# A change to a kernel

A Trainium2 kernel in Tile for eight cores. Each change is traced through the code before it is run; then its result is given, and at the end why.

## The inputs

From the reference program:

~~~python
kernel_name = 'mk_seq_postln_d1_jaxref_r4_b59cee'
_drawn_inputs = setup_float32
def setup_float32(seed: int=0):
    np.random.seed(seed)
    _w = jnp.asarray
    def _L0_attn_setup():
        import jax, jax.numpy as jnp
        import numpy as np
        IN_FEATURES = 512
        HEAD_NUM = 64
        D = IN_FEATURES // HEAD_NUM
        SCALE = float(np.sqrt(D))
        key = jax.random.key(0)
        ks = jax.random.split(key, 9)
        F = IN_FEATURES
        x = jax.random.normal(ks[0], (4, 256, F), dtype=jnp.float32)
        w = lambda k: jax.random.normal(k, (F, F), dtype=jnp.float32) * 0.02
        b = lambda k: jax.random.normal(k, (F,), dtype=jnp.float32) * 0.01
        return {'x': x, 'Wq': w(ks[1]), 'bq': b(ks[2]), 'Wk': w(ks[3]), 'bk': b(ks[4]), 'Wv': w(ks[5]), 'bv': b(ks[6]), 'Wo': w(ks[7]), 'bo': b(ks[8])}
    _L0_attn_in = _L0_attn_setup()
    def _L0_ffn_setup():
        import jax, jax.numpy as jnp
        import numpy as np
        TOPK = 6
        CAP = 256
        ROUTE_SCALE = 1.0
        key = jax.random.key(0)
        k = jax.random.split(key, 6)
        B, T, C = (2, 512, 512)
        E, H, HS = (64, 64, 128)
        std = 0.01
        return {'x': jax.random.normal(k[0], (B, T, C), jnp.float32), 'w_gate': jax.random.normal(k[1], (C, E), jnp.float32) * std, 'w_shared_up': jax.random.normal(k[2], (C, 2 * HS), jnp.float32) * std, 'w_shared_down': jax.random.normal(k[3], (HS, C), jnp.float32) * std, 'w_up': jax.random.normal(k[4], (E, C, 2 * H), jnp.float32) * std, 'w_down': jax.random.normal(k[5], (E, H, C), jnp.float32) * std}
    _L0_ffn_in = _L0_ffn_setup()
    _d = {'L0_attn_x': _L0_attn_in['x'], 'L0_attn_Wq': _L0_attn_in['Wq'], 'L0_attn_bq': _L0_attn_in['bq'], 'L0_attn_Wk': _L0_attn_in['Wk'], 'L0_attn_bk': _L0_attn_in['bk'], 'L0_attn_Wv': _L0_attn_in['Wv'], 'L0_attn_bv': _L0_attn_in['bv'], 'L0_attn_Wo': _L0_attn_in['Wo'], 'L0_attn_bo': _L0_attn_in['bo'], 'L0_ffn_w_gate': _L0_ffn_in['w_gate'], 'L0_ffn_w_shared_up': _L0_ffn_in['w_shared_up'], 'L0_ffn_w_shared_down': _L0_ffn_in['w_shared_down'], 'L0_ffn_w_up': _L0_ffn_in['w_up'], 'L0_ffn_w_down': _L0_ffn_in['w_down']}
    _x0 = _d['L0_attn_x']
    _d['L0_attn_x'] = jax.random.normal(jax.random.fold_in(jax.random.key(0), 1), (1, 2048, 512), dtype=_x0.dtype)
    del _x0
    return _d
def setup_float32(seed=0):
    import zlib
    import numpy as np
    out = dict(_drawn_inputs(seed))
    spreads = {}
    factors = {'L0_attn_Wq': 8.0,
     'L0_attn_bq': 8.0,
     'L0_attn_Wk': 8.0,
     'L0_attn_bk': 8.0,
     'L0_attn_Wv': 7.693,
     'L0_attn_bv': 8.0,
     'L0_attn_Wo': 6.288,
     'L0_attn_bo': 5.907,
     'L0_ffn_w_gate': 8.0,
     'L0_ffn_w_shared_up': 8.0,
     'L0_ffn_w_shared_down': 8.0,
     'L0_ffn_w_up': 8.0,
     'L0_ffn_w_down': 8.0}
    for name, (base, spread) in spreads.items():
        noise = np.random.default_rng([zlib.crc32(name.encode()), seed]).standard_normal(out[name].shape)
        drawn = base * np.exp(spread * noise) if base else spread * noise
        out[name] = jnp.asarray(drawn.astype(out[name].dtype))
    for name, factor in factors.items():
        out[name] = (out[name] * factor).astype(out[name].dtype)
    return out
def setup_inputs():
    return {k: jnp.asarray(v).astype(jnp.bfloat16) for k, v in setup_float32(0).items()}
~~~

## The kernel

This version passes the check below. Parts that the changes do not touch are left out, as marked.

~~~python
import heapq
import numpy as np
import concourse.bass as bass
import concourse.tile as tile
from concourse import mybir
D = mybir.dt
ACT = mybir.ActivationFunctionType
ALU = mybir.AluOpType
AX = mybir.AxisListType
GROUPS = [list(range(8))]
PSUM = bass.MemoryType.PSUM
def input_shard_spec():
    c8 = ("core_a", "core_b", "hbm")
    return {
        "L0_attn_Wq": (None, c8),
        "L0_attn_Wk": (None, c8),
        "L0_attn_Wv": (None, c8),
        "L0_attn_bq": (c8,),
        "L0_attn_bk": (c8,),
        "L0_attn_bv": (c8,),
    }
class Task:
    def __init__(self, eng, dur, fn, deps, prio, acq, rel, lat):
        self.eng, self.dur, self.fn, self.prio = eng, dur, fn, prio
        self.deps = [d for d in deps if d is not None]
        self.acq, self.rel, self.lat = acq, rel, lat
        self.end = None
class Plan:
    SAME = {"DVE": 0.13, "ACT": 0.13, "PE": 0.0}
    def __init__(self, res):
        self.tasks = []
        self.res = {k: [0.0] * v for k, v in res.items()}
    def add(self, eng, dur, fn, deps=(), prio=0, acq=None, rel=(), lat=0.0):
        t = Task(eng, dur, fn, deps, prio, acq, rel, lat)
        self.tasks.append(t)
        return t
    def order(self):
        pending = list(self.tasks)
        free = {}
        out = []
        while pending:
            cand = {}
            for t in pending:
                if any(d.end is None for d in t.deps):
                    continue
                r = max([d.end + d.lat + (self.SAME.get(t.eng, 0.0) if d.eng == t.eng else 0.2) for d in t.deps], default=0.0)
                if t.acq is not None:
                    pool = self.res[t.acq]
                    if not pool:
                        continue
                    r = max(r, min(pool))
                cand.setdefault(t.eng, []).append((max(r, 0.0 if t.eng[0] == "*" else free.get(t.eng, 0.0)), t))
            best = None
            for eng, lst in cand.items():
                s0 = min(s for s, _ in lst)
                s, t = min(((s, t) for s, t in lst if s <= s0 + (0.25 if t.prio < 25 else 1e-9)), key=lambda p: p[1].prio)
                if best is None or s < best[0]:
                    best = (s, t)
            assert best is not None, "no runnable step"
            s, t = best
            if t.acq is not None:
                self.res[t.acq].remove(min(self.res[t.acq]))
            t.start, t.end = s, s + t.dur
            free[t.eng] = t.end
            for r in t.rel:
                self.res[r].append(t.end + 0.15)
            pending.remove(t)
            out.append(t)
        return out
def kernel(tc, ins, outs):
    nc = tc.nc
    x = ins["L0_attn_x"][0]
    out = outs[0][0]
    SC = float(1.0 / np.sqrt(8.0))
    ET = mybir.EngineType
    sel_np = np.zeros((64, 128), np.float32)
    for r in range(8):
        sel_np[r * 8 : r * 8 + r, :] = 1.0
    sel_dram = nc.inline_tensor(sel_np, name="sel_table")
    slot_np = np.tile(np.arange(32, dtype=np.float32)[None, :] - 200.0, (128, 1))
    slot_dram = nc.inline_tensor(slot_np, name="slot_table")
    from contextlib import ExitStack
    with ExitStack() as es:
        cp = es.enter_context(tc.tile_pool(name="const", bufs=1))
        ptp = es.enter_context(tc.tile_pool(name="ptp", bufs=7))
        sm = es.enter_context(tc.tile_pool(name="small", bufs=2))
        wk = es.enter_context(tc.tile_pool(name="work", bufs=1))
        psA = es.enter_context(tc.tile_pool(name="psA", bufs=2, space=PSUM))
        psB = es.enter_context(tc.tile_pool(name="psB", bufs=3, space=PSUM))
        psC = es.enter_context(tc.tile_pool(name="psC", bufs=1, space=PSUM))
        es.enter_context(tc.manual_schedule(engines={ET.PE, ET.Activation, ET.DVE}))
        def bank(dt=D.float32, shape=(128, 512)):
            return psB.tile(list(shape), dt, tag="bank", name="bank")
        def big():
            return psA.tile([128, 1024], D.float32, tag="big", name="big")
        def accb():
            return psC.tile([128, 512], D.float32, tag="acc", name="acc")
        P = Plan({"bank": 3, "big": 2, "acc": 1, "pt": 7, "or": 4, "xg": 4})
        xsrc = x.rearrange("(t p) f -> p t f", p=128)
        xn = []
        for c in range(8):
            t = wk.tile([128, 2, 512], D.bfloat16, tag="xn", bufs=8, name=f"xn{c}")
# ... lines 103 to 105 left out
        wqk = cp.tile([128, 4, 128], D.bfloat16, name="wqk")
        wv = cp.tile([128, 4, 64], D.bfloat16, name="wv")
        nc.scalar.dma_start(out=wqk[:, :, 64:128], in_=ins["L0_attn_Wq"].rearrange("(p k) n -> p k n", k=4))
        nc.scalar.dma_start(out=wqk[:, :, 0:64], in_=ins["L0_attn_Wk"].rearrange("(p k) n -> p k n", k=4))
        bqk_b = cp.tile([128, 1], D.bfloat16, name="bqk_b")
# ... lines 111 to 113 left out
        bv_c = cp.tile([128, 64], D.bfloat16, name="bv_c")
        nc.scalar.dma_start(out=bv_c[:], in_=ins["L0_attn_bv"].rearrange("(o n) -> o n", o=1).to_broadcast([128, 64]))
        bo_c = cp.tile([128, 512], D.bfloat16, name="bo_c")
        nc.scalar.dma_start(out=bo_c[:], in_=ins["L0_attn_bo"].rearrange("(o n) -> o n", o=1).to_broadcast([128, 512]))
        identb = cp.tile([128, 128], D.bfloat16, name="identb")
        nc.gpsimd.memset(identb[:], 1.0)
# ... lines 120 to 123 left out
        wsrc = cp.tile([128, 512], D.bfloat16, name="wsrc")
        nc.vector.memset(wsrc[:], 0.0)
        Q2 = wk.tile([128, 2048], D.float16, tag="Q2", name="Q2")
        K2 = wk.tile([128, 2048], D.float16, tag="K2", name="K2")
        KB = wk.tile([128, 2, 512], D.float16, tag="KB", name="KB")
        vaug = wk.tile([128, 16, 65], D.float16, name="vaug")
        nc.vector.memset(vaug[:, :, 64:65], 1.0)
        identf = cp.tile([128, 128], D.float32, name="identf")
        nc.gpsimd.tensor_copy(identf[:], identb[:])
        onesb = cp.tile([128, 128], D.bfloat16, name="onesb")
        nc.gpsimd.memset(onesb[:], 1.0)
        ltri = cp.tile([128, 128], D.bfloat16, name="ltri")
# ... lines 136 to 140 left out
        eps = cp.tile([128, 1], D.float32, name="eps")
        nc.gpsimd.memset(eps[:], 1e-5)
        zz = cp.tile([128, 64], D.float32, name="zz")
        nc.gpsimd.memset(zz[:], 0.0)
        magic = cp.tile([128, 1], D.float32, name="magic")
        nc.gpsimd.memset(magic[:], 1.5)
        bqk = cp.tile([128, 1], D.float32, name="bqk")
        bqs = cp.tile([128, 1], D.float32, name="bqs")
        G = {}
        T = {}
        def step(key, eng, dur, fn, deps=(), **kw):
            T[key] = P.add(eng, dur, fn, [T[d] for d in deps], **kw)
            return T[key]
        def pec(cols):
            return cols * 0.00051
        for c in range(8):
            step(("x", c), f"*x{c}", 3.0 + 0.8 * c, lambda: None)
        def bias_fn():
            nc.vector.tensor_copy(bqk[:], bqk_b[:])
            nc.vector.tensor_scalar_mul(bqs[:], bqk[:], SC)
# ... lines 161 to 164 left out
        KLP, VMP, VMB = 26, 20, "bank"
        EVS = {(0,0),(0,1),(1,0),(1,1),(2,0),(2,1),(3,0),(3,1)}
        def EVD(c, half):
            return (c, half) in EVS
        def tr_fn(c, half):
            if half == 0:
                xT[c] = wk.tile([128, 4, 512], D.bfloat16, tag="xT", bufs=4, name=f"xT{c}")
            pt = psA.tile([128, 2048], D.bfloat16, tag="big", name="big")
            for j in range(2):
                for kt in range(4):
                    nc.tensor.transpose(
                        pt[:, (j * 4 + kt) * 128 : (j * 4 + kt) * 128 + 128],
                        xn[2 * c + half][:, j, :].rearrange("p (a k) -> p k a", k=4)[:, kt, :],
                        identb[:],
                    )
            G["tr", c, half] = pt
        def ev_fn(c, half):
            dst = xT[c][:, :, half * 256 : half * 256 + 256].rearrange("p k (j a) -> p j k a", j=2)
            src = G["tr", c, half][:, 0:1024].rearrange("p (j k a) -> p j k a", j=2, k=4)
            if EVD(c, half):
                nc.vector.tensor_copy(dst, src)
            else:
                nc.scalar.copy(dst, src)
        def qk_fn(c):
            pq = G["qk", c] = bank()
            for kt in range(4):
                nc.tensor.matmul(pq[:], lhsT=wqk[:, kt, :], rhs=xT[c][:, kt, :], start=(kt == 0), stop=(kt == 3))
        def v_fn(c):
            pv = G["v", c] = bank() if VMB == "bank" else big()
            for j in range(4):
                for kt in range(4):
                    nc.tensor.matmul(
                        pv[:, j * 64 : j * 64 + 64],
                        lhsT=xT[c][:, kt, j * 128 : j * 128 + 128],
                        rhs=wv[:, kt, :],
                        start=(j == 0 and kt == 0),
                        stop=(j == 3 and kt == 3),
                        skip_group_check=True,
                    )
        def cs(c):
            return slice(512 * c, 512 * c + 512)
        def kev_fn(c):
            nc.scalar.activation(K2[0:64, cs(c)], G["qk", c][0:64, :], ACT.Identity, bias=bqk[0:64, :])
        def kb_fn(c):
            nc.gpsimd.tensor_copy(KB[64:128, c // 2, :], K2[0:64, cs(c)])
        def klo_fn(c):
            nc.vector.scalar_tensor_tensor(
                out=K2[64:128, cs(c)], in0=G["qk", c][0:64, :], scalar=bqk[0:64, :], in1=K2[0:64, cs(c)],
                op0=ALU.add, op1=ALU.subtract,
            )
        def one_fn(c):
            nc.gpsimd.memset(K2[96:97, cs(c)], 1.0)
        def qev_fn(c):
            nc.scalar.activation(Q2[64:128, cs(c)], G["qk", c][64:128, :], ACT.Identity, scale=SC, bias=bqs[64:128, :])
        def qd_fn(c):
            if c == 0:
                nc.vector.tensor_scalar(
                    out=Q2[0:64, cs(c)], in0=G["qk", c][64:128, :], scalar1=SC, scalar2=bqs[64:128, :],
                    op0=ALU.mult, op1=ALU.add,
                )
            else:
                nc.gpsimd.tensor_copy(Q2[0:64, cs(c)], Q2[64:128, cs(c)])
        def vev_fn(c):
            nc.scalar.copy(
                vaug[:, 4 * c : 4 * c + 4, 0:64], G["v", c][:, 0:256].rearrange("p (j f) -> p j f", j=4)
            )
        for c in range(4):
            for half in range(2):
                deps = [("x", 2 * c + half)]
                step(("tr", c, half), "PE", pec(1024), lambda c=c, h=half: tr_fn(c, h), deps, prio=10 + c, acq="big")
                on_dve = EVD(c, half)
                step(
                    ("ev", c, half), "DVE" if on_dve else "ACT", 0.6 if on_dve else 0.9,
                    lambda c=c, h=half: ev_fn(c, h), [("tr", c, half)], prio=10 + c, rel=["big"],
                )
            ev = [("ev", c, 0), ("ev", c, 1)]
# ... lines 241 to 243 left out
            if c == 0:
                step(("qd", c), "DVE", 0.6, lambda c=c: qd_fn(c), [("qev", c)], prio=10 + c)
            else:
                step(("qd", c), "POOL", 0.55, lambda c=c: qd_fn(c), [("qev", c)], prio=20 + c)
            step(
                ("klo", c), "DVE", 0.6, lambda c=c: klo_fn(c), [("kev", c), ("qd", c)], prio=KLP + c, rel=["bank"]
            )
            step(("one", c), "POOL", 0.3, lambda c=c: one_fn(c), [("klo", c)], prio=24 + c)
            if c % 2 == 1:
                step(("kb", c), "POOL", 0.55, lambda c=c: kb_fn(c), [("kev", c)], prio=19 + c)
        for c in range(4):
            ev = [("ev", c, 0), ("ev", c, 1)]
            step(("vm", c), "PE", 0.6, lambda c=c: v_fn(c), ev + ["wl", ("qk", 3)], prio=VMP + c, acq=VMB)
            step(("vev", c), "ACT", 0.3, lambda c=c: vev_fn(c), [("vm", c)], prio=VMP + c, rel=[VMB])
        def lw_fn():
            wo_b = wk.tile([128, 4, 512], D.bfloat16, tag="xT", bufs=4, name="wo_b")
            nc.sync.dma_start(out=wo_b[:], in_=ins["L0_attn_Wo"].rearrange("(k p) n -> p k n", p=128))
            wg_b = cp.tile([128, 4, 64], D.bfloat16, name="wg_b")
            nc.sync.dma_start(out=wg_b[:], in_=ins["L0_ffn_w_gate"].rearrange("(p k) n -> p k n", k=4))
            sel = cp.tile([8, 128], D.float32, name="sel")
            nc.sync.dma_start(out=sel[:], in_=sel_dram[bass.ds(pid * 8, 8), :])
            slotf = cp.tile([128, 32], D.float32, name="slotf")
            nc.sync.dma_start(out=slotf[:], in_=slot_dram[:, :])
            slotb = cp.tile([128, 32], D.bfloat16, name="slotb")
            nc.gpsimd.tensor_copy(slotb[:], slotf[:])
            G.update(slotb=slotb)
            xo = [cp.tile([128, 512], D.bfloat16, name=f"xo{h}") for h in range(2)]
            for h in range(2):
                nc.sync.dma_start(out=xo[h][:], in_=x[bass.ds(pid * 128 + h * 1024, 128), :])
            wsu = cp.tile([128, 4, 256], D.bfloat16, name="wsu")
            nc.sync.dma_start(out=wsu[:], in_=ins["L0_ffn_w_shared_up"].rearrange("(p k) n -> p k n", k=4))
            wsd = cp.tile([128, 512], D.bfloat16, name="wsd")
            nc.sync.dma_start(out=wsd[:], in_=ins["L0_ffn_w_shared_down"][:, :])
            wu, wd = [], []
            for g in range(8):
                t = cp.tile([128, 8, 4, 128], D.bfloat16, name=f"wu{g}")
# ... lines 280 to 283 left out
            for g in range(4):
                t = cp.tile([128, 8, 512], D.bfloat16, name=f"wd{g}")
# ... lines 286 to 290 left out
            wo = [wk.tile([128, 2, 512], D.float32r, tag="wo", bufs=2, name=f"wo{i}") for i in range(2)]
            for i in range(2):
                nc.gpsimd.tensor_copy(wo[i][:], wo_b[:, 2 * i : 2 * i + 2, :])
            wg = cp.tile([128, 4, 64], D.float32, name="wg")
            nc.gpsimd.tensor_copy(wg[:], wg_b[:])
            selb = cp.tile([8, 128], D.bfloat16, name="selb")
            nc.gpsimd.tensor_copy(selb[:], sel[:])
            xob = [cp.tile([128, 512], D.float32, name=f"xob{h}") for h in range(2)]
# ... lines 299 to 302 left out
        feats = [wk.tile([128, 8, 64], D.float32, tag="or", bufs=4, name=f"feats{h}") for h in range(2)]
        fr = [wk.tile([128, 8, 64], D.float32, tag="or", bufs=4, name=f"fr{h}") for h in range(2)]
        mx = cp.tile([128, 16, 2], D.float32, name="mx")
        P1E = 0
        CH = [(0, 2), (2, 3), (5, 3), (8, 3), (11, 3), (14, 2)]
        def p1_mm(j, u):
            ps = G["p1", j, u] = big()
            nc.tensor.matmul(
                ps[:, 0:512], lhsT=Q2[0:64, j * 128 : j * 128 + 128], rhs=K2[0:64, 1024 * u : 1024 * u + 512],
                start=True, stop=True,
            )
            nc.tensor.matmul(
                ps[:, 512:1024], lhsT=Q2[64:128, j * 128 : j * 128 + 128], rhs=KB[64:128, u, :],
                start=True, stop=True,
            )
        def p1_red(j, u):
            nc.vector.tensor_reduce(out=mx[:, j, u : u + 1], in_=G["p1", j, u][:], axis=AX.X, op=ALU.max)
# ... lines 320 to 326 left out
        def mr_red(c):
            j0, n = CH[c]
            G["m4", c] = sm.tile([128, 4], D.bfloat16, tag="m4", name="m4")
            nc.vector.tensor_reduce(out=G["m4", c][:, 0:n], in_=mx[:, j0 : j0 + n, :], axis=AX.X, op=ALU.max)
        def mr_tr(c):
            pm = G["pm", c] = bank(D.bfloat16, (128, 1024))
            for j in range(CH[c][1]):
                nc.tensor.transpose(pm[0:1, j * 128 : j * 128 + 128], G["m4", c][:, j : j + 1], identb[:])
        def mr_ev(c):
            j0, n = CH[c]
            nc.scalar.mul(Q2[96:97, j0 * 128 : (j0 + n) * 128], G["pm", c][0:1, 0 : n * 128], -1.0)
        def s_fn(c, tt):
            j0, n = CH[c]
            ps = G["s", c, tt] = bank()
            nc.tensor.matmul(
                ps[:, 0 : n * 128], lhsT=K2[:, tt * 128 : tt * 128 + 128],
                rhs=Q2[:, j0 * 128 : (j0 + n) * 128], start=True, stop=True,
            )
        def e_fn(c, tt):
            n = CH[c][1]
            pt = G["pt", c, tt] = ptp.tile([128, 384], D.float16, tag="pt", name="pt")
            nc.scalar.activation(pt[:, 0 : n * 128], G["s", c, tt][:, 0 : n * 128], ACT.Exp)
# ... lines 349 to 361 left out
        def n_fn(c):
            j0, n = CH[c]
            accv = G["acc", c][:, 0 : n * 65].rearrange("p (j f) -> p j f", j=n)
            rc = sm.tile([128, 4, 1], D.float32, tag="rc", name="rc")
            nc.vector.reciprocal(rc[:, 0:n], accv[:, :, 64:65])
            nc.vector.tensor_tensor(
                out=feats[c // 3][:, j0 % 8 : j0 % 8 + n, :],
                in0=accv[:, :, 0:64],
                in1=rc[:, 0:n].to_broadcast([128, n, 64]),
                op=ALU.mult,
            )
        def nb_fn(c):
            j0, n = CH[c]
            f = feats[c // 3][:, j0 % 8 : j0 % 8 + n, :]
            nc.gpsimd.tensor_tensor(out=f, in0=f, in1=bv_c[:].unsqueeze(1).to_broadcast([128, n, 64]), op=ALU.add)
# ... lines 377 to 400 left out
        def a2a_fn(h):
            with tc.collective(replica_groups=GROUPS, shared_outs=[fr[h][:]], sems=1) as cc:
                (r,) = cc.sems
                inc = cc.remote_dma_broadcast_einops(fr[h][:], feats[h][:], remote_sem=r, rearrange="R p S f -> S p R f")
                cc.wait_inc(r, inc, acquire=[fr[h][:]])
        for h in range(2):
            step(("a2a", h), "*cc", 3.0 + (2.0 if h == 0 else 0.5), lambda h=h: a2a_fn(h), [("nb", 3 * h + i) for i in range(3)])
        x1 = [cp.tile([128, 512], D.float32, name=f"x1_{h}") for h in range(2)]
        x1T = [cp.tile([128, 4, 128], D.bfloat16, name=f"x1T{h}") for h in range(2)]
        def pbank(h):
            return big() if h == 0 else bank()
        def pa_tr(h):
            pf = G["pf", h] = pbank(h)
            fv = fr[h][:].rearrange("p r f -> p (r f)")
            for kt in range(4):
                nc.tensor.transpose(pf[:, kt * 128 : kt * 128 + 128], fv[:, kt * 128 : kt * 128 + 128], identf[:])
        def pa_ev(h):
            G["fT", h] = sm.tile([128, 4, 128], D.float32r, tag="fx", bufs=1, name="fT")
            nc.scalar.copy(G["fT", h][:], G["pf", h][:, 0:512].rearrange("p (k a) -> p k a", k=4))
        def pa_wo(h):
            pw = G["pw", h] = pbank(h)
            for kt in range(4):
                nc.tensor.matmul(pw[:, 0:512], lhsT=G["fT", h][:, kt, :], rhs=G["wo"][kt // 2][:, kt % 2, :], start=(kt == 0), stop=(kt == 3))
        def pa_add(h):
            G["y", h] = sm.tile([128, 512], D.float32, tag="y", bufs=1, name="y")
            nc.vector.tensor_tensor(out=G["y", h][:], in0=G["pw", h][:, 0:512], in1=G["xo"][h][:], op=ALU.add)
        def ln_stats(key, src):
            st = sm.tile([128, 6], D.float32, tag="lnst", name="st")
            nc.vector.bn_stats(out=st[:], in_=src())
            G["mv", key] = sm.tile([128, 2], D.float32, tag="lnmv", name="mv")
            nc.vector.bn_aggr(out=G["mv", key][:], in_=st[:])
        def ln_newton(key):
            rs = G["rs", key] = sm.tile([128, 1], D.float32, tag="lnrs", name="rs")
            ve = G["ve", key] = sm.tile([128, 1], D.float32, tag="lnve", name="ve")
            nc.vector.tensor_scalar_add(ve[:], G["mv", key][:, 1:2], 1e-5)
            ri = rs[:].bitcast(D.int32)
            nc.vector.tensor_scalar(out=ri, in0=ve[:].bitcast(D.int32), scalar1=1, scalar2=None, op0=ALU.logical_shift_right)
            nc.vector.tensor_scalar(out=ri, in0=ri, scalar1=-1.0, scalar2=float(0x5F3759DF), op0=ALU.mult, op1=ALU.add)
        def ln_newton2(key):
            rs, ve = G["rs", key], G["ve", key]
            w = sm.tile([128, 1], D.float32, tag="lnw", name="w")
            for _ in range(3):
                nc.gpsimd.tensor_tensor(out=w[:], in0=rs[:], in1=rs[:], op=ALU.mult)
                nc.gpsimd.tensor_tensor(out=w[:], in0=w[:], in1=ve[:], op=ALU.mult)
                nc.gpsimd.tensor_scalar(out=w[:], in0=w[:], scalar1=-0.5, scalar2=1.5, op0=ALU.mult, op1=ALU.add)
                nc.gpsimd.tensor_tensor(out=rs[:], in0=rs[:], in1=w[:], op=ALU.mult)
        def ln_sqrt(key):
            G["sd", key] = sm.tile([128, 1], D.float32, tag="lnsd", name="sd")
            nc.scalar.activation(G["sd", key][:], G["mv", key][:, 1:2], ACT.Sqrt, bias=eps[:])
        def ln_recip(key):
            G["rs", key] = sm.tile([128, 1], D.float32, tag="lnrs", name="rs")
            nc.vector.reciprocal(G["rs", key][:], G["sd", key][:])
        def ln_norm(key, dst, src):
            nc.vector.tensor_scalar(
                out=dst, in0=src, scalar1=G["mv", key][:, 0:1], scalar2=G["rs", key][:],
                op0=ALU.subtract, op1=ALU.mult,
            )
        def pb_tr(h):
            px = G["px", h] = pbank(h)
            for kt in range(4):
                nc.tensor.transpose(
                    px[:, kt * 128 : kt * 128 + 128],
                    x1[h][:].rearrange("p (a k) -> p k a", k=4)[:, kt, :],
                    identf[:],
                )
        def pb_ev1(h):
            nc.scalar.copy(x1T[h][:], G["px", h][:, 0:512].rearrange("p (k a) -> p k a", k=4))
        def pb_ev2(h):
            G["xf", h] = sm.tile([128, 4, 128], D.float32, tag="fx", bufs=1, name="xf")
            nc.vector.tensor_copy(G["xf", h][:], G["px", h][:, 0:512].rearrange("p (k a) -> p k a", k=4))
        def pg_mm(h):
            pg = G["pg", h] = pbank(h)
            for kt in range(4):
                nc.tensor.matmul(
                    pg[:, 0:64], lhsT=G["xf", h][:, kt, :], rhs=G["wg"][:, kt, :], start=(kt == 0), stop=(kt == 3)
                )
        msk = [cp.tile([128, 64], D.bfloat16, name=f"msk{h}") for h in range(2)]
        wgt = [cp.tile([128, 64], D.float32, name=f"wgt{h}") for h in range(2)]
        cnt = [cp.tile([1, 64], D.bfloat16, name=f"cnt{h}") for h in range(2)]
        cntr = [cp.tile([8, 64], D.bfloat16, name=f"cntr{h}") for h in range(2)]
        def g_tanh(h):
            G["gs", h] = sm.tile([128, 64], D.float32, tag="gs", name="gs")
            nc.scalar.activation(G["gs", h][:], G["pg", h][:, 0:64], ACT.Tanh, scale=0.5)
        def g_top(h):
            s = G["gs", h]
            nc.vector.tensor_scalar(out=s[:], in0=s[:], scalar1=0.5, scalar2=0.5, op0=ALU.mult, op1=ALU.add)
            t8 = sm.tile([128, 8], D.float32, tag="t8", name="t8")
            nc.vector.max(out=t8[:], in_=s[:])
            gt = sm.tile([128, 64], D.float32, tag="ggt", name="ggt")
            ngt = sm.tile([128, 1], D.float32, tag="gngt", name="gngt")
            nc.vector.tensor_scalar(out=gt[:], in0=s[:], scalar1=t8[:, 5:6], scalar2=None, op0=ALU.is_gt)
            eq = sm.tile([128, 64], D.float32, tag="geq", name="geq")
            nc.vector.tensor_scalar(out=eq[:], in0=s[:], scalar1=t8[:, 5:6], scalar2=None, op0=ALU.is_equal)
            nc.vector.tensor_reduce(out=ngt[:], in_=gt[:], axis=AX.X, op=ALU.add)
            pre = sm.tile([128, 64], D.float32, tag="gpre", name="gpre")
# ... lines 496 to 503 left out
        def g_wgt(h):
            s = G["gs", h]
            ws = sm.tile([128, 1], D.float32, tag="gws", name="gws")
            nc.vector.tensor_tensor(out=s[:], in0=s[:], in1=msk[h][:], op=ALU.mult)
            nc.vector.tensor_reduce(out=ws[:], in_=s[:], axis=AX.X, op=ALU.add)
            nc.vector.reciprocal(ws[:], ws[:])
            nc.vector.tensor_scalar_mul(wgt[h][:], s[:], ws[:])
        def c_mm(h):
            G["pc", h] = pbank(h)
            nc.tensor.matmul(G["pc", h][0:1, 0:64], lhsT=onesb[:, 0:1], rhs=msk[h][:], start=True, stop=True)
        def c_ev(h):
            nc.scalar.copy(cnt[h][:], G["pc", h][0:1, 0:64])
        def c_ag(h):
            with tc.collective(replica_groups=GROUPS, shared_outs=[cntr[h][:]], sems=1) as cc:
                (r,) = cc.sems
                inc = cc.remote_dma_broadcast_einops(cntr[h][:], cnt[h][:], remote_sem=r, repeat="R p e -> S (R p) e")
                cc.wait_inc(r, inc, acquire=[cntr[h][:]])
        def g2_mm(h):
            pp = G["pp", h] = pbank(h)
            nc.tensor.matmul(pp[:, 0:64], lhsT=ltri[:], rhs=msk[h][:], start=True, stop=False)
            if h == 1:
                nc.tensor.matmul(pp[:, 0:64], lhsT=onesb[0:8, :], rhs=cntr[0][:], start=False, stop=False)
            nc.tensor.matmul(pp[:, 0:64], lhsT=G["selb"][:], rhs=cntr[h][:], start=False, stop=True)
        def grouped(t):
            return t[:].rearrange("p (Q b i) -> p Q i b", Q=8, b=2)
        def natural(t):
            return t.rearrange("p (Q i b) -> p Q i b", Q=8, b=2)
        wf = [cp.tile([128, 64], D.float32, name=f"wf{h}") for h in range(2)]
        wfg = [cp.tile([128, 64], D.bfloat16, name=f"wfg{h}") for h in range(2)]
        def g2_wf(h):
            nc.vector.scalar_tensor_tensor(
                out=wf[h][:], in0=G["pp", h][:, 0:64], scalar=256.0, in1=wgt[h][:], op0=ALU.is_lt, op1=ALU.mult
            )
            nc.vector.tensor_copy(grouped(wfg[h]), natural(wf[h][:]))
        loc = [cp.tile([128, 64], D.float32, name=f"loc{h}") for h in range(2)]
        locg = [cp.tile([128, 64], D.bfloat16, name=f"locg{h}") for h in range(2)]
        flag = [cp.tile([1, 1], D.int32, name=f"flag{h}") for h in range(2)]
        def gl_mm(h):
            G["pl", h] = pbank(h)
            nc.tensor.matmul(G["pl", h][:, 0:64], lhsT=ltri[:], rhs=msk[h][:], start=True, stop=True)
        def gl_m(h):
            nc.vector.scalar_tensor_tensor(
                out=loc[h][:], in0=G["pl", h][:, 0:64], scalar=-200.0, in1=msk[h][:], op0=ALU.add, op1=ALU.mult
            )
            nc.vector.tensor_copy(grouped(locg[h]), natural(loc[h][:]))
        def flag_fn(h):
            fm = sm.tile([1, 1], D.float32, tag="fm", name="fm")
            nc.vector.tensor_reduce(out=fm[:], in_=cnt[h][:], axis=AX.X, op=ALU.max)
            nc.vector.tensor_copy(flag[h][:], fm[:])
        for h in range(2):
            p0 = 20 if h == 0 else 22
            PB = "big" if h == 0 else "bank"
            step(("pa_tr", h), "PE", 0.84, lambda h=h: pa_tr(h), [("a2a", h)] + [("p1r", 12, 1)] * (h == 0), prio=p0, acq=PB)
            step(("pa_ev", h), "ACT", 0.48, lambda h=h: pa_ev(h), [("pa_tr", h)], prio=p0, rel=[PB])
            step(("pa_wo", h), "PE", pec(2048), lambda h=h: pa_wo(h), [("pa_ev", h), "lw"], prio=p0, acq=PB)
            step(("pa_add", h), "DVE", 0.6, lambda h=h: pa_add(h), [("pa_wo", h)], prio=p0, rel=[PB])
            step(("l1s", h), "DVE", 0.75, lambda h=h: ln_stats(("a", h), lambda: G["y", h][:]), [("pa_add", h)], prio=p0)
            if h == 0:
                step(("l1q", h), "DVE", 0.5, lambda h=h: ln_newton(("a", h)), [("l1s", h)], prio=p0)
                step(("l1r", h), "POOL", 2.0, lambda h=h: ln_newton2(("a", h)), [("l1q", h)], prio=p0)
            else:
                step(("l1q", h), "ACT", 2.8, lambda h=h: ln_sqrt(("a", h)), [("l1s", h)], prio=p0)
                step(("l1r", h), "DVE", 0.2, lambda h=h: ln_recip(("a", h)), [("l1q", h)], prio=p0)
            step(("l1n", h), "DVE", 0.6, lambda h=h: ln_norm(("a", h), x1[h][:], G["y", h][:]), [("l1r", h)], prio=p0)
            step(("pb_tr", h), "PE", 0.84, lambda h=h: pb_tr(h), [("l1n", h)], prio=p0, acq=PB)
            step(("pb_e1", h), "ACT", 0.48, lambda h=h: pb_ev1(h), [("pb_tr", h)], prio=p0)
            step(("pb_e2", h), "DVE", 0.6, lambda h=h: pb_ev2(h), [("pb_e1", h)], prio=p0, rel=[PB])
            step(("pg", h), "PE", 0.5, lambda h=h: pg_mm(h), [("pb_e2", h), "lw"], prio=p0, acq=PB)
            step(("gtanh", h), "ACT", 0.15, lambda h=h: g_tanh(h), [("pg", h)], prio=p0, rel=[PB])
            step(("gtop", h), "DVE", 1.8, lambda h=h: g_top(h), [("gtanh", h)], prio=p0)
            step(("gwgt", h), "DVE", 0.8, lambda h=h: g_wgt(h), [("gtop", h)], prio=p0)
            step(("cmm", h), "PE", 0.05, lambda h=h: c_mm(h), [("gtop", h)], prio=p0, acq=PB)
            step(("cev", h), "ACT", 0.1, lambda h=h: c_ev(h), [("cmm", h)], prio=p0, rel=[PB])
            step(("cag", h), "*cc", 3.0, lambda h=h: c_ag(h), [("cev", h)])
            step(
                ("g2mm", h), "PE", 0.15, lambda h=h: g2_mm(h), [("cag", h), ("cag", 0)], prio=p0, acq=PB
            )
            step(("g2wf", h), "DVE", 0.2, lambda h=h: g2_wf(h), [("g2mm", h), ("gwgt", h)], prio=p0, rel=[PB])
            step(("glmm", h), "PE", 0.05, lambda h=h: gl_mm(h), [("gtop", h)], prio=p0, acq=PB)
            step(("glm", h), "DVE", 0.4, lambda h=h: gl_m(h), [("glmm", h)], prio=p0, rel=[PB])
            step(("flag", h), "DVE", 0.35, lambda h=h: flag_fn(h), [("cev", h)], prio=p0)
        Hs = [cp.tile([128, 128], D.bfloat16, name=f"Hs{h}") for h in range(2)]
        x1b = [cp.tile([128, 512], D.bfloat16, name=f"x1b{h}") for h in range(2)]
        hT = [cp.tile([128, 8, 128], D.bfloat16, name=f"hT{h}") for h in range(2)]
        oh, ohw, xg, oT = {}, {}, {}, {}
        def x1b_fn(h):
            nc.gpsimd.tensor_copy(x1b[h][:], x1[h][:])
        def oh_fn(h, q):
            if q % 2 == 0:
                oh[h, q // 2] = wk.tile([128, 32, 32], D.bfloat16, tag="xn", bufs=8, name=f"oh{h}{q}")
            nc.vector.tensor_tensor(
                out=oh[h, q // 2][:, 16 * (q % 2) : 16 * (q % 2) + 16, :],
                in0=locg[h][:, 16 * q : 16 * q + 16].unsqueeze(2).to_broadcast([128, 16, 32]),
                in1=G["slotb"][:].unsqueeze(1).to_broadcast([128, 16, 32]), op=ALU.is_equal,
            )
        def ohw_fn(h, k):
            ohw[h, k] = wk.tile([128, 32, 32], D.bfloat16, tag="xn", bufs=8, name=f"ohw{h}{k}")
            nc.gpsimd.tensor_tensor(
                out=ohw[h, k][:], in0=oh[h, k][:],
                in1=wfg[h][:, 32 * k : 32 * k + 32].unsqueeze(2).to_broadcast([128, 32, 32]), op=ALU.mult,
            )
        def ga_fn(h, q, k2):
            if k2 == 0:
                xg[h, q] = wk.tile([128, 4, 512], D.bfloat16, tag="xT", bufs=4, name=f"xg{h}{q}")
            ps = G["ga", h, q, k2] = big()
            for i in range(2):
                nc.tensor.matmul(
                    ps[:, 512 * i : 512 * i + 512],
                    lhsT=x1b[h][:].rearrange("p (a k) -> p k a", k=4)[:, 2 * k2 + i, :],
                    rhs=oh[h, q // 2][:, 16 * (q % 2) : 16 * (q % 2) + 16, :].rearrange("p e s -> p (e s)"),
                    start=True, stop=True,
                )
        def ge_fn(h, q, k2):
            dst = xg[h, q][:, 2 * k2 : 2 * k2 + 2, :].rearrange("p k s -> p (k s)")
            (nc.scalar.copy if k2 == 0 else nc.vector.tensor_copy)(dst, G["ga", h, q, k2][:])
        def um_fn(h, q):
            ps = G["u", h, q] = bank()
            for g in range(4):
                Q, b = 2 * q + g // 2, g % 2
                for kt in range(4):
                    for i in range(4):
                        e = 8 * Q + 2 * i + b
                        o = (4 * g + i) * 32
                        nc.tensor.matmul(
                            ps[32 * i : 32 * i + 32, 128 * g : 128 * g + 128], lhsT=xg[h, q][:, kt, o : o + 32],
                            rhs=G["wu"][e // 8][:, e % 8, kt, :],
                            start=(g == 0 and kt == 0), stop=(g == 3 and kt == 3), skip_group_check=True,
                        )
        def ua_fn(h, q):
            sg = G["sg", h, q] = sm.tile([128, 4, 64], D.bfloat16, tag="sg", bufs=3, name="sg")
            nc.scalar.activation(sg[:], G["u", h, q][:].rearrange("p (g n) -> p g n", g=4)[:, :, 0:64], ACT.Silu)
        def ux_fn(h, q):
            hq = G["hq", h, q] = sm.tile([128, 4, 64], D.bfloat16, tag="hq", bufs=2, name="hq")
            nc.vector.tensor_tensor(
                out=hq[:], in0=G["u", h, q][:].rearrange("p (g n) -> p g n", g=4)[:, :, 64:128], in1=G["sg", h, q][:],
                op=ALU.mult,
            )
        def ht_fn(h, q):
            pt = G["ht", h, q] = bank(D.bfloat16, (128, 1024))
            for k in range(2):
                nc.tensor.transpose(
                    pt[:, 128 * k : 128 * k + 128],
                    G["hq", h, q][:, 2 * k : 2 * k + 2, :].rearrange("p g n -> p (g n)"), identb[:],
                )
        def he_fn(h, q):
            nc.vector.tensor_copy(
                hT[h][:, 2 * q : 2 * q + 2, :].rearrange("p k s -> p (k s)"), G["ht", h, q][:, 0:256]
            )
        def dm_fn(h, Q):
            ps = G["d", h, Q] = big()
            for b in range(2):
                for i in range(4):
                    nc.tensor.matmul(
                        ps[32 * i : 32 * i + 32, 512 * b : 512 * b + 512],
                        lhsT=hT[h][64 * b : 64 * b + 64, Q, 32 * i : 32 * i + 32],
                        rhs=G["wd"][Q // 2][64 * b : 64 * b + 64, 4 * (Q % 2) + i, :],
                        start=True, stop=True, skip_group_check=True,
                    )
        def de_fn(h, Q):
            o = G["or", h, Q] = wk.tile([128, 1024], D.bfloat16, tag="or", bufs=4, name="orr")
            (nc.scalar.copy if DEA(Q) else nc.vector.tensor_copy)(o[:], G["d", h, Q][:])
        def DEA(Q):
            return Q % 4 != 3
        def ot_fn(h, k):
            pt = G["ot", h, k] = bank(D.bfloat16, (128, 1024))
            w = ohw[h, k][:].rearrange("p e s -> p (e s)")
            for g in range(8):
                nc.tensor.transpose(pt[:, 128 * g : 128 * g + 128], w[:, 128 * g : 128 * g + 128], identb[:])
        def oe_fn(h, k):
            if k == 0:
                oT[h] = wk.tile([128, 16, 128], D.bfloat16, tag=("Q2", "K2")[h], name=f"oT{h}")
            nc.vector.tensor_copy(
                oT[h][:, 8 * k : 8 * k + 8, :].rearrange("p g t -> p (g t)"), G["ot", h, k][:]
            )
        def cm_fn(h, Q):
            if Q == 0:
                G["po", h] = accb()
                nc.tensor.matmul(G["po", h][:], lhsT=Hs[h][:], rhs=G["wsd"][:], start=True, stop=False)
            for b in range(2):
                nc.tensor.matmul(
                    G["po", h][:], lhsT=oT[h][:, 2 * Q + b, :], rhs=G["or", h, Q][:, 512 * b : 512 * b + 512],
                    start=False, stop=(Q == 7 and b == 1),
                )
        def us_mm(h):
            ps = G["us", h] = bank()
            for which in range(2):
                for kt in range(4):
                    nc.tensor.matmul(
                        ps[:, which * 128 : which * 128 + 128], lhsT=G["wsu"][:, kt, which * 128 : which * 128 + 128],
                        rhs=x1T[h][:, kt, :],
                        start=(which == 0 and kt == 0), stop=(which == 1 and kt == 3), skip_group_check=True,
                    )
        def us_act(h):
            sg = G["sgs", h] = sm.tile([128, 4, 64], D.bfloat16, tag="sg", bufs=3, name="sg")
            nc.scalar.activation(sg[:, 0:2, :].rearrange("p a b -> p (a b)"), G["us", h][:, 128:256], ACT.Silu)
        def us_mul(h):
            nc.vector.tensor_tensor(
                out=Hs[h][:], in0=G["us", h][:, 0:128], in1=G["sgs", h][:, 0:2, :].rearrange("p a b -> p (a b)"),
                op=ALU.mult,
            )
        ovw = cp.tile([128, 64], D.float32, name="ovw")
        ovs = cp.tile([128, 128], D.bfloat16, name="ovs")
        ovh = cp.tile([128, 128], D.bfloat16, name="ovh")
        def over_fn(h):
            rv = nc.values_load(
                flag[h][:], engines={ET.PE, ET.Activation, ET.DVE}, min_val=0, max_val=128,
                skip_runtime_bounds_check_because="a count of 128 tokens' selections of one expert",
            )
            with tc.If(rv > 32):
                nc.vector.scalar_tensor_tensor(
                    out=ovw[:], in0=loc[h][:], scalar=-168.0, in1=wf[h][:], op0=ALU.is_ge, op1=ALU.mult
                )
                nc.vector.tensor_tensor(out=ovw[:], in0=ovw[:], in1=msk[h][:], op=ALU.mult)
                ps = accb()
                for e in range(64):
                    b = e % 2
                    for kt in range(4):
                        nc.tensor.matmul(
                            ps[:, 0:128], lhsT=G["wu"][e // 8][:, e % 8, kt, :], rhs=x1T[h][:, kt, :],
                            start=(kt == 0), stop=(kt == 3),
                        )
                    nc.scalar.activation(ovs[64:128, :], ps[0:64, 0:128], ACT.Silu)
                    nc.vector.tensor_tensor(
                        out=ovh[64 * b : 64 * b + 64, :], in0=ps[64:128, 0:128], in1=ovs[64:128, :], op=ALU.mult
                    )
                    nc.tensor.matmul(
                        ps[:], lhsT=ovh[64 * b : 64 * b + 64, :],
                        rhs=G["wd"][e // 16][64 * b : 64 * b + 64, (e % 16) // 2, :], start=True, stop=True,
                    )
                    nc.vector.scalar_tensor_tensor(
                        out=x1[h][:], in0=ps[:], scalar=ovw[:, e : e + 1], in1=x1[h][:], op0=ALU.mult, op1=ALU.add
                    )
        def l2_add(h):
            G["y2", h] = sm.tile([128, 512], D.float32, tag="y", bufs=1, name="y")
            nc.vector.tensor_tensor(out=G["y2", h][:], in0=G["po", h][:], in1=x1[h][:], op=ALU.add)
        def l2_norm(h, q):
            og = G["og", h, q] = cp.tile([128, 256], D.bfloat16, name=f"og{h}{q}")
            ln_norm(("b", h), og[:], G["y2", h][:, 256 * q : 256 * q + 256])
        def fin(h, q):
            tag = "wo" if h == 0 else ("Q2", "K2")[q]
            o = wk.tile([128, 8, 256], D.bfloat16, tag=tag, bufs=2 if h == 0 else 1, name=f"oall{h}{q}")
            with tc.collective(replica_groups=GROUPS, shared_outs=[o[:]], sems=1) as cc:
                (r,) = cc.sems
                inc = cc.remote_dma_broadcast_einops(o[:], G["og", h, q][:], remote_sem=r, repeat="R p f -> S p R f")
                cc.wait_inc(r, inc, acquire=[o[:]])
            dst = out[h * 1024 : (h + 1) * 1024, 256 * q : 256 * q + 256].rearrange("(r p) f -> p r f", p=128)
            for i in range(2):
                nc.sync.dma_start(out=dst[:, 4 * i : 4 * i + 4], in_=o[:, 4 * i : 4 * i + 4])
        last_e = ("e", 5, 15)
        for h in range(2):
            p0 = 200 + 100 * h
            step(("x1b", h), "POOL", 0.65, lambda h=h: x1b_fn(h), [("l1n", h)], prio=20)
            step(("usm", h), "PE", pec(1024), lambda h=h: us_mm(h), [("pb_e1", h), ("e", 5, 10)], prio=p0 + 40, acq="bank")
            step(("usa", h), "ACT", 0.2, lambda h=h: us_act(h), [("usm", h), last_e], prio=p0 + 40)
            step(("usx", h), "DVE", 0.2, lambda h=h: us_mul(h), [("usa", h)], prio=p0 + 40, rel=["bank"])
            for q in range(4):
                step(("oh", h, q), "DVE", 0.6, lambda h=h, q=q: oh_fn(h, q), [("glm", h), "lw", ("tr", 3, 1)], prio=p0)
                for k2 in range(2):
                    step(
                        ("ga", h, q, k2), "PE", pec(1024), lambda h=h, q=q, k2=k2: ga_fn(h, q, k2),
                        [("oh", h, q), ("x1b", h), "lw"],
                        prio=p0 + 1 + q, acq="big",
                    )
                    step(
                        ("ge", h, q, k2), "ACT" if k2 == 0 else "DVE", 0.92 if k2 == 0 else 1.13,
                        lambda h=h, q=q, k2=k2: ge_fn(h, q, k2), [("ga", h, q, k2)] + ([("um", 0, q)] if h else []),
                        prio=p0 + 1 + q, rel=["big"],
                    )
                step(
                    ("um", h, q), "PE", 1.15, lambda h=h, q=q: um_fn(h, q), [("ge", h, q, 0), ("ge", h, q, 1)],
                    prio=p0 + 1 + q, acq="bank",
                )
                step(("ua", h, q), "ACT", 0.28, lambda h=h, q=q: ua_fn(h, q), [("um", h, q), last_e], prio=p0 + 1 + q)
                step(("ux", h, q), "DVE", 0.35, lambda h=h, q=q: ux_fn(h, q), [("ua", h, q)], prio=p0 + 1 + q, rel=["bank"])
                step(("ht", h, q), "PE", 0.14, lambda h=h, q=q: ht_fn(h, q), [("ux", h, q)], prio=p0 + 1 + q, acq="bank")
                step(("he", h, q), "DVE", 0.22, lambda h=h, q=q: he_fn(h, q), [("ht", h, q)], prio=p0 + 1 + q, rel=["bank"])
            for k in range(2):
                step(
                    ("ohw", h, k), "POOL", 1.1, lambda h=h, k=k: ohw_fn(h, k),
                    [("g2wf", h), ("oh", h, 2 * k), ("oh", h, 2 * k + 1)], prio=p0,
                )
                step(
                    ("ot", h, k), "PE", 0.55, lambda h=h, k=k: ot_fn(h, k), [("ohw", h, k)], prio=p0 + 20, acq="bank"
                )
                step(
                    ("oe", h, k), "DVE", 0.62, lambda h=h, k=k: oe_fn(h, k), [("ot", h, k), ("s", 5, 15)],
                    prio=p0 + 20, rel=["bank"],
                )
            step(
                ("over", h), "*ov", 0.0, lambda h=h: over_fn(h),
                [("flag", h), ("g2wf", h), last_e] + ([("l2a", 0)] if h else []), lat=0.5,
            )
            for Q in range(8):
                step(("dm", h, Q), "PE", 0.35, lambda h=h, Q=Q: dm_fn(h, Q), [("he", h, Q // 2)], prio=p0 + 10 + Q, acq="big")
                step(
                    ("de", h, Q), "ACT" if DEA(Q) else "DVE", 0.92 if DEA(Q) else 1.13, lambda h=h, Q=Q: de_fn(h, Q),
                    [("dm", h, Q)], prio=p0 + 10 + Q, acq="or", rel=["big"],
                )
                step(
                    ("cm", h, Q), "PE", pec(1024) + (0.27 if Q == 0 else 0.0), lambda h=h, Q=Q: cm_fn(h, Q),
                    [("de", h, Q), ("oe", h, Q // 4)] + ([("cm", h, Q - 1)] if Q else [("usx", h), ("over", h)]),
                    prio=p0 + 30 + Q, acq="acc" if Q == 0 else None, rel=["or"],
                )
            step(("l2a", h), "DVE", 0.6, lambda h=h: l2_add(h), [("cm", h, 7)], prio=7, rel=["acc"])
            step(("l2s", h), "DVE", 0.75, lambda h=h: ln_stats(("b", h), lambda: G["y2", h][:]), [("l2a", h)], prio=7)
            step(("l2q", h), "ACT", 2.8, lambda h=h: ln_sqrt(("b", h)), [("l2s", h)], prio=7)
            step(("l2r", h), "DVE", 0.2, lambda h=h: ln_recip(("b", h)), [("l2q", h)], prio=7)
            for q in range(2):
                step(("l2n", h, q), "DVE", 0.35, lambda h=h, q=q: l2_norm(h, q), [("l2r", h)], prio=7)
                step(("fin", h, q), "*cc", 7.0, lambda h=h, q=q: fin(h, q), [("l2n", h, q), ("s", 5, 15)])
        wps = accb()
        for _ in range(8):
            nc.tensor.matmul(wps[:], lhsT=wsrc[:, 0:128], rhs=wsrc[:], start=True, stop=True)
        seq = P.order()
        pe_end = 0.0
        for t in seq:
            if t.eng == "PE":
                gap = t.start - pe_end
                if pe_end > 0.0 and t.start < T["av", 0, 0].start and gap > 0.35:
                    for _ in range(int((gap - 0.08) / 0.27)):
                        nc.tensor.matmul(wps[:], lhsT=wsrc[:, 0:128], rhs=wsrc[:], start=True, stop=True)
                pe_end = t.end
            t.fn()
~~~

## The check

Each version is built for the chip and then run in the instruction-level simulator with its race detector on. The run must end, and the outputs must be finite and agree with the reference within bounds. A version can fail by a data race, a semaphore race, a deadlock, NaN or inf, wrong values, a read of memory that it has not written, or a refusal by the build. The simulator fills memory that was never written with NaN and refuses most reads of bytes that still belong to an earlier tile. Tile gives a tile its slot at its first write; tiles of one tag take their slots in the order in which the code first writes them, while other ready work may be reordered; a deadlock over slots is found when the kernel is built.

## Change 1, to the kernel above

~~~diff
--- before.py
+++ after.py
@@ -7,6 +7,7 @@
 ACT = mybir.ActivationFunctionType
 ALU = mybir.AluOpType
 AX = mybir.AxisListType
+SLOTS = 16
 GROUPS = [list(range(8))]
 PSUM = bass.MemoryType.PSUM
 def input_shard_spec():
@@ -78,6 +79,7 @@
         sel_np[r * 8 : r * 8 + r, :] = 1.0
     sel_dram = nc.inline_tensor(sel_np, name="sel_table")
     slot_np = np.tile(np.arange(32, dtype=np.float32)[None, :] - 200.0, (128, 1))
+    slot_np[:, SLOTS:] = 999.0
     slot_dram = nc.inline_tensor(slot_np, name="slot_table")
     from contextlib import ExitStack
     with ExitStack() as es:
@@ -702,37 +704,47 @@
                 op=ALU.mult,
             )
         ovw = cp.tile([128, 64], D.float32, name="ovw")
-        ovs = cp.tile([128, 128], D.bfloat16, name="ovs")
-        ovh = cp.tile([128, 128], D.bfloat16, name="ovh")
         def over_fn(h):
             rv = nc.values_load(
                 flag[h][:], engines={ET.PE, ET.Activation, ET.DVE}, min_val=0, max_val=128,
                 skip_runtime_bounds_check_because="a count of 128 tokens' selections of one expert",
             )
-            with tc.If(rv > 32):
+            with tc.If(rv > SLOTS):
                 nc.vector.scalar_tensor_tensor(
-                    out=ovw[:], in0=loc[h][:], scalar=-168.0, in1=wf[h][:], op0=ALU.is_ge, op1=ALU.mult
+                    out=ovw[:], in0=loc[h][:], scalar=SLOTS - 200.0, in1=wf[h][:], op0=ALU.is_ge, op1=ALU.mult
                 )
                 nc.vector.tensor_tensor(out=ovw[:], in0=ovw[:], in1=msk[h][:], op=ALU.mult)
-                ps = accb()
-                for e in range(64):
-                    b = e % 2
+                ps = big()
+                acc = accb()
+                for g in range(16):
                     for kt in range(4):
                         nc.tensor.matmul(
-                            ps[:, 0:128], lhsT=G["wu"][e // 8][:, e % 8, kt, :], rhs=x1T[h][:, kt, :],
+                            ps[:, 0:512].rearrange("p (e n) -> p e n", e=4), lhsT=x1T[h][:, kt, :],
+                            rhs=G["wu"][g // 2][:, 4 * (g % 2) : 4 * (g % 2) + 4, kt, :],
                             start=(kt == 0), stop=(kt == 3),
                         )
-                    nc.scalar.activation(ovs[64:128, :], ps[0:64, 0:128], ACT.Silu)
+                    u = ps[:, 0:512].rearrange("p (e n) -> p e n", e=4)
+                    sg = sm.tile([128, 4, 64], D.bfloat16, tag="ov3", bufs=1, name="sg")
+                    nc.scalar.activation(sg[:], u[:, :, 0:64], ACT.Silu)
+                    ov = sm.tile([128, 4, 64], D.float32, tag="ov", bufs=1, name="ov")
+                    nc.vector.tensor_tensor(out=ov[:], in0=u[:, :, 64:128], in1=sg[:], op=ALU.mult)
                     nc.vector.tensor_tensor(
-                        out=ovh[64 * b : 64 * b + 64, :], in0=ps[64:128, 0:128], in1=ovs[64:128, :], op=ALU.mult
+                        out=ov[:], in0=ov[:], in1=ovw[:, 4 * g : 4 * g + 4].unsqueeze(2).to_broadcast([128, 4, 64]),
+                        op=ALU.mult,
                     )
-                    nc.tensor.matmul(
-                        ps[:], lhsT=ovh[64 * b : 64 * b + 64, :],
-                        rhs=G["wd"][e // 16][64 * b : 64 * b + 64, (e % 16) // 2, :], start=True, stop=True,
-                    )
-                    nc.vector.scalar_tensor_tensor(
-                        out=x1[h][:], in0=ps[:], scalar=ovw[:, e : e + 1], in1=x1[h][:], op0=ALU.mult, op1=ALU.add
-                    )
+                    for k in range(2):
+                        nc.tensor.transpose(
+                            ps[:, 512 + 128 * k : 640 + 128 * k], ov[:, 2 * k : 2 * k + 2, :].rearrange("p e n -> p (e n)"),
+                            identf[:],
+                        )
+                    oh2 = sm.tile([128, 2, 128], D.bfloat16, tag="ov2", bufs=1, name="ov2")
+                    nc.vector.tensor_copy(oh2[:].rearrange("p k t -> p (k t)"), ps[:, 512:768])
+                    for k in range(2):
+                        nc.tensor.matmul(
+                            acc[:], lhsT=oh2[:, k, :], rhs=G["wd"][g // 4][:, 2 * (g % 4) + k, :],
+                            start=(g == 0 and k == 0), stop=(g == 15 and k == 1),
+                        )
+                nc.vector.tensor_tensor(out=x1[h][:], in0=acc[:], in1=x1[h][:], op=ALU.add)
         def l2_add(h):
             G["y2", h] = sm.tile([128, 512], D.float32, tag="y", bufs=1, name="y")
             nc.vector.tensor_tensor(out=G["y2", h][:], in0=G["po", h][:], in1=x1[h][:], op=ALU.add)
@@ -791,7 +803,8 @@
                 )
             step(
                 ("over", h), "*ov", 0.0, lambda h=h: over_fn(h),
-                [("flag", h), ("g2wf", h), last_e] + ([("l2a", 0)] if h else []), lat=0.5,
+                [("flag", h), ("g2wf", h), ("x1b", h), last_e, ("l2a", 0) if h else ("n", 5)], lat=0.5,
+                acq="big", rel=["big"],
             )
             for Q in range(8):
                 step(("dm", h, Q), "PE", 0.35, lambda h=h, Q=Q: dm_fn(h, Q), [("he", h, Q // 2)], prio=p0 + 10 + Q, acq="big")
~~~

### Trace

1. The diff, hunk by hunk.
   - `SLOTS = 16`: a new module constant.
   - `slot_np[:, SLOTS:] = 999.0`: columns 16 to 31 of the slot table, which reach `slotf` and then `slotb` (bf16).
   - `over_fn`: `ovs` and `ovh` go; the branch is `rv > SLOTS`; the `ovw` threshold is `SLOTS - 200.0`. PSUM is now one `big()` tile (4 KiB, two banks) and `accb()` (one bank). New SBUF tags `ov3`, `ov`, `ov2`, bufs=1, lie in `sm`. The loop runs 16 groups of 4 experts with token-major matmuls, fp32 transposes through `identf`, and one 32-matmul accumulation in `acc`.
   - The `over` step: new deps `("x1b", h)` and `("n", 5)`, with `acq="big", rel=["big"]`.

2. Slot table. A selected token has `loc = rank - 200`, where the rank comes from `ltri`; unselected entries are 0. Slots 0 to 15 hold -200 to -185, and integers to 256 are exact in bf16. 999.0 needs 10 significant bits, so bf16 rounds it to 1000. Could 1000 equal any `locg`? `locg` ranges over -200 to -73, and 0. No match, so one-hot columns 16 to 31 are zero, `xg` columns there are zero, and their outputs are zero. Zero times zero gives no NaN.

3. Threshold. Rank 16 gives loc = -184, and `SLOTS - 200.0` is -184, so `is_ge` takes ranks 16 upward. Rank 15 (-185) stays in the slots. The old pair was 32 and -168, the same relation. An unselected entry has loc 0 >= -184, but the comparison is then multiplied by `wf`, which carries `wgt` and so `msk`, and the second multiply by `msk` zeroes it again. Are ranks zero-based? The old constants used slot 0 = -200 with the same `loc`, so the split point moves consistently. The flag is the maximum count per expert: count 16 uses ranks 0 to 15 and needs no overflow; 17 takes the branch.

4. Does the branch run? Per core and half there are 128 tokens times 6 selections over 64 experts, a mean of 12. A maximum above 16 is nearly certain, so the new body executes and must be right numerically.

5. Up matmul, g=0: `lhsT=x1T[0][:, kt, :]` is [128 K, 128 tokens] bf16; `rhs` is `wu[0][:, 0:4, 0, :]`, [128, 4, 128], 512 columns with an expert step of 512 elements. Output `ps[:, 0:512]` viewed [128, 4, 128] is 2 KiB, one bank. g=7: `wu[3]`, experts 4 to 7, so e = 28 to 31. g=15: `wu[7]`, 60 to 63. The old index `wu[e // 8][:, e % 8]` agrees. K order: `x1T` is written from `px` transposed by `p (a k) -> p k a`, the same operand as before with roles exchanged; K rows agree. Result: token on partitions, hidden in the free dim.

6. Halves. The old code applied Silu to `ps[0:64]` (hidden 0 to 63) and multiplied by 64:128. The new code takes `u[:, :, 0:64]` and `u[:, :, 64:128]`; this matches. `sg` bf16 [128,4,64] and `ov` fp32. The multiply has one PSUM input, one SBUF input, both from partition 0: allowed. The weight multiply uses `ovw[:, 4g:4g+4]` broadcast over 64, per token and expert: right, since tokens lie on partitions. Scaling before the down projection is linear, hence equivalent.

7. Transpose. `ov[:, 2k:2k+2, :]` flattened is [128, 128] fp32 contiguous; `identf` is fp32 and PSUM out is fp32 at 512 + 128k, width 128: k=1 ends at 768. That is bank 2 of the tile. The transposed rows are expert 2k (rows 0 to 63) and 2k+1 (rows 64 to 127). Copied to `oh2` bf16.

8. Down matmul. rhs is `wd[g // 4][:, 2*(g % 4)+k, :]`. Expert e = 4g + 2k + b. The old index gives tile e // 16 = g // 4, rows 64b, column (e % 16)//2 = 2(g % 4) + k. For g=15, k=1: `wd[3]`, column 7, experts 62, 63. Agreement. K=128 sums both experts. Does the main path contradict it? `dm_fn` uses `wd[Q // 2][64b.., 4*(Q % 2)+i]` with e = 8Q+2i+b: for Q=1, i=3, b=1, e=15, column 7. Consistent.

9. Accumulation. `acc` starts at g=0,k=0 and stops at g=15,k=1. Do other matmuls between open a group in that bank? The up matmuls and transposes write `ps`, in other banks. The Trainium skill's PSUM page says a `first_mm` clears only the bank containing its output, so `acc`'s bits survive. In `ps`, up writes bank one and transposes bank two; each up group is closed by kt=3 before the next.

10. Reuse within the loop: g=1's matmul overwrites `ps[:, 0:512]` after Silu and the DVE multiply read it; Tile tracks these dependencies, inside one `If` and on the three engines in `engines=`. The bufs=1 tags: g+1's `sg` first write comes after all g's readers in program order. `sg` is last read by the multiply, `ov` by the transposes, `oh2` by the matmuls. All these releases precede the next request, so no cycle appears.

11. Slot order. Is `big` free at the over step? `acq="big"` reserves one of two; engine `*ov`, duration 0, `rel` returns it at end + 0.15. In emission order a pending `big` tile may still be held by another step, whose release the planner has scheduled at a time but whose evacuation step may be emitted later? `self.res[r].append` happens only when the releasing task is itself chosen, so its reader is already in `out`. With two slots and one held unreleased, the count stays at two live at most. But does tag rotation alternate slots so that `over` meets the held one? Tile assigns from a free pool, so a released slot serves.

12. `accb`: one buffer, and `over` does not acquire "acc". For h=0, `("n", 5)` is added. Who holds acc before? Chunks 0 to 5 of av, with `n` reading `accv`; the release lies in a left-out `av`/`n` step. With `n` 5 emitted, all its readers precede `accb()` in `over`. For h=1, `("l2a", 0)` read `po`, and `cm(1,0)` depends on `("over", 1)`. `cm(0,0)` likewise depends on `over` 0. Could chunk 4's n follow chunk 5's? Acc has one planner slot, so with chunk 4 planned first, chunk 5 acquires only after. No overlap.

13. x1. `x1[h]` is altered after `x1b` is emitted by the new dep; `pb_tr` reads x1 earlier, since `last_e` and `g2wf` descend from `pb_tr`. `x1T` is written by `pb_e1`, an ancestor of gtop via pb_e2. `l2_add` reads x1 after `cm` 7, after `over`. `wu`, `wd` are set by lw, an ancestor of `pg`. `wf`, `msk`, `loc`: is `glm` an ancestor of `over`? The deps list flag, g2wf, x1b, last_e and `("l2a", 0)` or `("n", 5)`; g2wf does not descend from `glm`. The old list did not have it either. In the planner, glm (prio 20, DVE, ready after gtop) starts long before g2wf, which waits for a 3.0 collective after cev. The oh steps too need glm. So `loc` is emitted before the read on the plan's timing.

14. Space. `ovs` and `ovh` free 512 B; `sg` 512, `ov` 1024, `ov2` 512 add 2 KiB per partition, net about 1.5 KiB. The growth is small and the full total cannot be formed from the printed lines. PSUM: psA 4, psB 3, psC 1 banks, unchanged.

15. Operand checks. matmul bf16 with bf16; fp32 transpose in, identity and out all fp32; `scalar=SLOTS - 200.0` a float; `acc` add reads one PSUM input. `wps` warm-up, also an `accb` tile, is emitted only before the first av. Precision: `ov` is rounded to bf16 after weighting, comparable with the main path's bf16.

16. Weighing. Indices, split point, weights, accumulation bits and release order close. The riskiest new access is `acc` in `over_fn(0)`, closed by `("n", 5)`; second is the extra `big` tile, closed by `acq="big", rel=["big"]`. A residual risk is the SBUF total and slot behaviour inside the `If`. The forecast is a pass.

Verdict before the run: it passes the check (chance of passing: 77 in 100).

### Result

The version passed the check.

## Why change 1 passed

A near version deadlocked:

~~~text
concourse.bass_interp.DeadlockException: Deadlock detected!
Tile sg_2383 (needed by I-2374, BassTileConditionalBlock from kernel.py::712) is waiting for a slot of tag 'sg' (without tag= or offset=, a tile's tag is its name) of pool 'small' (bufs=3); only 2 of that tag's slots are held (by sg_2165, sg_2367), but this control-flow block can't start until as many are free as its body uses.
If the tiles on a line above must be live at the same time, raise bufs= for their tag or give some of them another tag.
Core 0, ins I-2621, InstMatmult from kernel.py::629 deadlocked waiting for instruction I-2374, BassTileConditionalBlock from kernel.py::712 to start in instruction I-2621
[cut]
~~~

From that version to this one:

~~~diff
--- before.py
+++ after.py
@@ -725,5 +725,5 @@
                         )
                     u = ps[:, 0:512].rearrange("p (e n) -> p e n", e=4)
-                    sg = sm.tile([128, 4, 64], D.bfloat16, tag="sg", bufs=3, name="sg")
+                    sg = sm.tile([128, 4, 64], D.bfloat16, tag="ov3", bufs=1, name="sg")
                     nc.scalar.activation(sg[:], u[:, :, 0:64], ACT.Silu)
                     ov = sm.tile([128, 4, 64], D.float32, tag="ov", bufs=1, name="ov")
~~~

The easiest place to break is slot supply for the tiles first written inside `tc.If(rv > SLOTS)`. The rule comes from the message: a control-flow block "can't start until as many are free as its body uses".

In the near version the body's line was `tag="sg", bufs=3`, the tag that `ua_fn` and `us_act` also use. Two of the three slots were held, by sg_2165 and sg_2367, so one was free, and `sg_2383` kept the block I-2374 from starting. The body allocates `sg` once per trip, 16 trips; since one free slot did not let the block start, the body asks for more than one. The holders are likely outer `sg` tiles whose DVE readers, `ux_fn` or `us_mul`, stand behind the block in the manual order; the message names the tiles, not those readers. The matmul I-2621 then waited for the block.

The passing line `tag="ov3", bufs=1` gives the body a tag that nothing outside `over_fn` uses, as `ov` and `ov2` already had. The shared PSUM tags are covered differently: the planner's `acq="big"` sets one big slot aside, and `("n", 5)` or `("l2a", 0)` precedes the use of `accb()`. Being a build-time deadlock, the near version yields no program.

On a chip. No chip run of this version is shown, and a pass in the simulator leaves that open.

The trace in hindsight. The outcome was right, but only part of its reasoning reaches the real risk. Step 10 calls `sg`, `ov` and `oh2` cycle-free by looking at reuse within the loop; it never asks whether the block needs all its slots free before it starts, nor whether another step holds the same tag. Steps 11 and 12 do close the `big` and `acc` supply.

Step 13 is false in "`last_e` and `g2wf` descend from `pb_tr`": `g2wf` does, by the printed chain through `g2mm`, `cag`, `cev`, `cmm`, `gtop`, `gtanh`, `pg`, `pb_e2`, `pb_e1`, but nothing printed puts `last_e` behind `pb_tr`, and for h = 1 the order is the reverse, since `pb_tr` comes after the `a2a` that sends chunk 5's `feats`, which rest on that Exp. The `step` lines under `last_e` are left out; the step's conclusion stands on `g2wf` alone. Steps 2, 12 and 13 also lean on left-out `ltri`, `av` and `lw` lines. The pass settles the residual doubt on the SBUF total and slots inside the `If`.

To carry over. When a conditional body allocates tiles, check each tag it uses for holders outside the block whose readers are ordered after it: the block needs its slots free before it starts, so a private tag, an explicit reservation, a large enough `bufs=`, or dependencies that put those readers before the block can keep it from deadlock.
